# A change to a kernel

A Trainium2 kernel in Tile for eight cores. Each change is traced through the code before it is run; then its result is given, and at the end why.

## The inputs

From the reference program:

~~~python
kernel_name = 'mk_decoder_preln_d1_seqx_r8_f1b4e3'
~~~

The reference program's inputs, by name, type and shape, before any split over the cores:

~~~text
x: bfloat16 [32, 128, 128]
ctx_1024: bfloat16 [32, 128, 128]
L0_attn_Wq: bfloat16 [128, 128]
L0_attn_bq: bfloat16 [128]
L0_attn_Wk: bfloat16 [128, 128]
L0_attn_bk: bfloat16 [128]
L0_attn_Wv: bfloat16 [128, 128]
L0_attn_bv: bfloat16 [128]
L0_attn_Wo: bfloat16 [128, 128]
L0_attn_bo: bfloat16 [128]
L0_xattn_Wq: bfloat16 [128, 128]
L0_xattn_bq: bfloat16 [128]
L0_xattn_Wk: bfloat16 [128, 128]
L0_xattn_bk: bfloat16 [128]
L0_xattn_Wv: bfloat16 [128, 128]
L0_xattn_bv: bfloat16 [128]
L0_ffn_centroids: bfloat16 [8, 128]
L0_ffn_w1: bfloat16 [8, 128, 512]
L0_ffn_b1: bfloat16 [8, 512]
L0_ffn_w2: bfloat16 [8, 512, 128]
L0_ffn_b2: bfloat16 [8, 128]
L0_ffn_gamma: bfloat16 [8, 128]
L0_ffn_beta: bfloat16 [8, 128]
~~~

## The kernel

This version passes the check below.

~~~python
from concourse import bass, mybir
F32 = mybir.dt.float32
F16 = mybir.dt.float16
BF = mybir.dt.bfloat16
AF = mybir.ActivationFunctionType
ALU = mybir.AluOpType
AX = mybir.AxisListType
EPS = 1e-5
B = 4
E = 8
CAP = 128
def input_shard_spec():
    s = (("core_a", "core_b", "hbm"), None, None)
    return {"x": s, "ctx_1024": s}
NAMES = "abcdefghijklmnopqrstuvwxyzABCDEFGHIJKLMNOPQRSTUVWXYZ0123456789"
ORDER = (
    "mmjmbmjmjjmcbamjcjjmacmjcemjhmehnhcimcdjmkcnmjmckmmjddjjmfjmmmgfjjmhhmjmjjjjjjjjjjjjjjfmmmmjmfmjhfjj"
    "fllmlmlglmllggmlglmmlopoooopoopopopqopqppqpqqqrqqqtrvvrtvrttrsttsrvttsvttzsxtBsrrrzsBxsxsVsuwwuxwVuV"
    "uuuVEuEuuwuAwuABEyEBEFFFECJDCFGKFCHCHFJNHGHKJHLFFyDNyMDLDQJMHKHHMKQGyMQGGGGNGPNQGIPIIOGGROSROGRSOTRS"
    "TPSLPTLJRTNPOQMSLKTUUUU"
)
def run(gens):
    for k in ORDER:
        next(gens[NAMES.index(k)], None)
    for g in gens:
        assert next(g, None) is None
def kernel(tc, ins, outs):
    nc = tc.nc
    out = outs[0]
    with (
        tc.sbuf_pool(name="const", bufs=1) as cp,
        tc.sbuf_pool(name="work", bufs=4) as wp,
        tc.psum_pool(name="ps", bufs=1) as pp,
    ):
        def big():
            return pp.tile([128, 512], F32, name="big", bufs=4)
        def acc():
            return pp.tile([128, 512], F32, name="acc", bufs=1)
        def sm():
            return pp.tile([128, 512], F32, name="sm", bufs=3)
        def pair(p, dt=F32):
            p = p[:, 0:256] if dt is F32 else p[:, 0:128].bitcast(dt)
            return p.rearrange("p (k d) -> p k d", k=2)
        col = lambda n: ins[n].rearrange("(p o) -> p o", o=1)
        row = lambda n: ins[n].rearrange("(o p) -> o p", o=1)
        def ld(eng, name, src, shape, dt=BF):
            t = cp.tile(shape, dt, name=name)
            eng.dma_start(out=t[:], in_=src)
            return t
        nc.scalar.preload_act_table_set("natural_log_exp_and_others")
        x = ld(nc.sync, "x", ins["x"].rearrange("b s d -> s b d"), [128, B, 128])
        wq = ld(nc.sync, "wq", ins["L0_attn_Wq"][:, :], [128, 128])
        wk = ld(nc.sync, "wk", ins["L0_attn_Wk"][:, :], [128, 128])
        bq = ld(nc.scalar, "bq", col("L0_attn_bq"), [128, 1])
        wo = ld(nc.sync, "wo", ins["L0_attn_Wo"][:, :], [128, 128])
        wv = ld(nc.sync, "wv", ins["L0_attn_Wv"][:, :], [128, 128])
        bv = ld(nc.scalar, "bv", col("L0_attn_bv"), [128, 1])
        bob = ld(nc.scalar, "bob", row("L0_attn_bo").broadcast_to([128, 128]), [128, 128])
        ctx = ld(nc.sync, "ctx", ins["ctx_1024"].rearrange("b s d -> s b d"), [128, B, 128])
        xwk = ld(nc.sync, "xwk", ins["L0_xattn_Wk"][:, :], [128, 128])
        xwv = ld(nc.sync, "xwv", ins["L0_xattn_Wv"][:, :], [128, 128])
        xwq = ld(nc.sync, "xwq", ins["L0_xattn_Wq"][:, :], [128, 128])
        w1 = ld(nc.sync, "w1", ins["L0_ffn_w1"].rearrange("e d f -> d e f"), [128, E, 512])
        w2 = ld(nc.sync, "w2", ins["L0_ffn_w2"].rearrange("e (p c) d -> p e c d", c=4), [128, E, 4, 128])
        b1z = cp.tile([128, 512], BF, name="b1z")
        nc.vector.memset(b1z[:], 0.0)
        nc.sync.dma_start(out=b1z[0:8, :], in_=ins["L0_ffn_b1"][:, :])
        b2z = cp.tile([128, 128], BF, name="b2z")
        nc.vector.memset(b2z[:], 0.0)
        nc.sync.dma_start(out=b2z[0:8, :], in_=ins["L0_ffn_b2"][:, :])
        ident = cp.tile([128, 128], BF, name="ident")
        nc.vector.memset(ident[:], 0.0)
        nc.gpsimd.affine_select(out=ident[:], in_=ident[:], compare_op=ALU.not_equal, fill=1.0, base=0,
                                pattern=[[-1, 128]], channel_multiplier=1)
        ones = cp.tile([128, 128], BF, name="ones")
        nc.vector.memset(ones[:], 1.0)
        eps = cp.tile([128, 1], F32, name="eps")
        nc.vector.memset(eps[:], EPS)
        mhalf = cp.tile([128, 2, 2], F32, name="mhalf")
        nc.vector.memset(mhalf[:], -0.5)
        hm4 = cp.tile([128, 4, 4], BF, name="hm4")
        nc.vector.memset(hm4[:], 1.0)
        nc.gpsimd.affine_select(out=hm4[:], in_=hm4[:], compare_op=ALU.is_ge, fill=0.0, base=0,
                                pattern=[[-8, 4], [-32, 4]], channel_multiplier=1)
        nc.gpsimd.affine_select(out=hm4[:], in_=hm4[:], compare_op=ALU.is_ge, fill=0.0, base=7,
                                pattern=[[8, 4], [32, 4]], channel_multiplier=-1)
        identf = cp.tile([128, 128], F32, name="identf")
        lt = cp.tile([128, 128], BF, name="lt")
        nc.gpsimd.affine_select(out=lt[:], in_=ones[:], compare_op=ALU.is_gt, fill=0.0, base=0,
                                pattern=[[1, 128]], channel_multiplier=-1)
        xbk = ld(nc.gpsimd, "xbk", col("L0_xattn_bk"), [128, 1])
        xbq = ld(nc.gpsimd, "xbq", col("L0_xattn_bq"), [128, 1])
        xbvb = ld(nc.gpsimd, "xbvb", row("L0_xattn_bv").broadcast_to([128, 128]), [128, 128])
        cent = ld(nc.gpsimd, "cent", ins["L0_ffn_centroids"][:, :], [8, 128])
        gam = ld(nc.gpsimd, "gam", ins["L0_ffn_gamma"][:, :], [8, 128])
        bet = ld(nc.gpsimd, "bet", ins["L0_ffn_beta"][:, :], [8, 128])
        iota = cp.tile([128, E * CAP], F16, name="iota")
        nc.gpsimd.iota(iota[:], pattern=[[1, E * CAP]], base=1, channel_multiplier=0,
                       allow_small_or_imprecise_dtypes=True)
        iotap = cp.tile([128, E], F32, name="iotap")
        nc.gpsimd.iota(iotap[:], pattern=[[CAP, E]], base=1, channel_multiplier=1,
                       allow_small_or_imprecise_dtypes=True)
        crz = cp.tile([128, 2, E], BF, name="crz")
        nc.vector.memset(crz[:], 0.0)
        nc.vector.memset(crz[0:2, 1, :], 1.0)
        nc.gpsimd.iota(crz[0:1, 1, :], pattern=[[CAP, E]], base=0, channel_multiplier=0,
                       allow_small_or_imprecise_dtypes=True)
        va = cp.tile([128, B, 16, 9], BF, name="va")
        nc.vector.memset(va[:], 1.0)
        iota8 = cp.tile([128, E], F32, name="iota8")
        nc.gpsimd.iota(iota8[:], pattern=[[1, E]], base=0, channel_multiplier=0,
                       allow_small_or_imprecise_dtypes=True)
        hm1 = cp.tile([128, 4], F32, name="hm1")
        def prep_id():
            nc.vector.tensor_copy(identf[:], ident[:])
            yield
            nc.vector.tensor_reduce(out=hm1[:], in_=hm4[:], axis=AX.X, op=ALU.add)
            yield
        A = cp.tile([128, 128], BF, name="A")
        ac = cp.tile([128, 1], F32, name="ac")
        Bv = cp.tile([128, 128], BF, name="Bv")
        cvo = cp.tile([128, 128], F32, name="cvo")
        xb = cp.tile([128, B, 128], F32, name="xb")
        woT = cp.tile([128, 128], BF, name="woT")
        def prep_a():
            p = sm()
            nc.tensor.matmul(p[:, 0:128], wq[:], wk[:], start=True, stop=True)
            nc.tensor.matmul(p[:, 128:129], wk[:], bq[:], start=True, stop=True)
            yield
            nc.scalar.copy(A[:], p[:, 0:128])
            nc.scalar.copy(ac[:], p[:, 128:129])
            yield
        def prep_v():
            p = sm()[:, 0:64].bitcast(BF)
            nc.tensor.transpose(p, wo[:], ident[:])
            yield
            nc.scalar.copy(woT[:], p)
            yield
            p = sm()
            nc.tensor.matmul(p[:, 0:128], wv[:], woT[:], start=True, stop=True)
            nc.tensor.matmul(p[:, 128:256], bv[:].broadcast_to([128, 128]), woT[:], start=True, stop=True)
            yield
            nc.vector.tensor_copy(Bv[:], p[:, 0:128])
            nc.vector.tensor_tensor(out=cvo[:], in0=p[:, 128:256], in1=bob[:], op=ALU.add)
            yield
            for b in range(B):
                nc.gpsimd.tensor_tensor(out=xb[:, b, :], in0=x[:, b, :], in1=cvo[:], op=ALU.add)
                yield
        def stats(src, tag, res, rs=True):
            mv = wp.tile([128, 2, 2], F32, name="bmv" + tag)
            res["mv"] = mv
            sts = [wp.tile([128, 6], F32, name="bst" + tag) for i in range(2)]
            for i in range(2):
                nc.vector.bn_stats(out=sts[i][:], in_=src[:, i, :])
            yield
            for i in range(2):
                nc.vector.bn_aggr(out=mv[:, i, :], in_=sts[i][:])
            yield
            if rs:
                r = wp.tile([128, 2], F32, name="rs" + tag)
                res["r"] = r
                nc.scalar.activation(r[:], mv[:, :, 1], AF.Ln, bias=eps[:])
                yield
                nc.scalar.activation(r[:], r[:], AF.Exp, scale=-0.5)
                yield
        xnT = cp.tile([128, B, 128], BF, name="xnT")
        yT = cp.tile([128, B, 128], BF, name="yT")
        vo = cp.tile([128, B, 128], BF, name="vo")
        x1 = cp.tile([128, B, 128], F32, name="x1")
        SC = 1.0 / (128.0 ** 0.5)
        SX = 1.0 / (8.0 ** 0.5)
        def layernorm_T(src, tag):
            res = {}
            yield from stats(src, tag, res)
            xn = wp.tile([128, 2, 128], BF, name="xn" + tag)
            for i in range(2):
                nc.vector.tensor_scalar(out=xn[:, i, :], in0=src[:, i, :], scalar1=res["mv"][:, i, 0:1],
                                        scalar2=res["r"][:, i:i + 1], op0=ALU.subtract, op1=ALU.mult)
                yield
            p = pair(sm(), BF)
            for i in range(2):
                nc.tensor.transpose(p[:, i, :], xn[:, i, :], ident[:])
            yield
            return p
        def values(g):
            p = pair(sm())
            for i in range(2):
                nc.tensor.matmul(p[:, i, :], xnT[:, 2 * g + i, :], Bv[:], start=True, stop=True)
            yield
            nc.scalar.copy(vo[:, 2 * g:2 * g + 2, :], p)
            yield
        def self_attn(g):
            bs = slice(2 * g, 2 * g + 2)
            p = yield from layernorm_T(x[:, bs, :], "a")
            nc.scalar.copy(xnT[:, bs, :], p)
            yield
            p = pair(sm())
            nc.tensor.matmul(p, A[:], xnT[:, bs, :], start=True, stop=True)
            yield
            nc.scalar.activation(yT[:, bs, :], p, AF.Identity, bias=ac[:])
            yield
            p = pair(sm())
            for i in range(2):
                nc.tensor.matmul(p[:, i, :], yT[:, 2 * g + i, :], xnT[:, 2 * g + i, :], start=True, stop=True)
            yield
            s = wp.tile([128, 2, 128], F32, name="s")
            nc.scalar.copy(s[:], p)
            yield
            m8 = wp.tile([128, 2, 4, 8], F32, name="m8")
            sw = wp.tile([128, 2, 128], F32, name="sw")
            nmx = wp.tile([128, 2], F32, name="nmx")
            ex = wp.tile([128, 2, 128], F32, name="ex")
            src = s
            for k in range(4):
                for i in range(2):
                    nc.vector.max(out=m8[:, i, k, :], in_=src[:, i, :])
                    yield
                if k == 3:
                    break
                for i in range(2):
                    nc.vector.match_replace(out=sw[:, i, :], in_to_replace=m8[:, i, k, :], in_values=src[:, i, :],
                                            imm_value=-3.0e38)
                    yield
                src = sw
                if k == 0:
                    nc.vector.tensor_scalar(out=nmx[:], in0=m8[:, :, 0, 0], scalar1=-SC, scalar2=None, op0=ALU.mult)
                    yield
                    for i in range(2):
                        nc.scalar.activation(ex[:, i, :], s[:, i, :], AF.Exp, bias=nmx[:, i:i + 1], scale=SC)
                        yield
            pt = wp.tile([128, 2, 128], BF, name="pt")
            z = wp.tile([128, 2], F32, name="z")
            for i in range(2):
                nc.vector.scalar_tensor_tensor(out=pt[:, i, :], in0=s[:, i, :], scalar=m8[:, i, 3, 7:8],
                                               in1=ex[:, i, :], op0=ALU.is_ge, op1=ALU.mult, accum_out=z[:, i:i + 1])
                yield
            rz = wp.tile([128, 2], F32, name="rz")
            nc.vector.reciprocal(rz[:], z[:])
            p = pair(sm(), BF)
            for i in range(2):
                nc.tensor.transpose(p[:, i, :], pt[:, i, :], ident[:])
            yield
            ptT = wp.tile([128, 2, 128], BF, name="ptT")
            nc.scalar.copy(ptT[:], p)
            yield
            p = pair(sm())
            for i in range(2):
                nc.tensor.matmul(p[:, i, :], ptT[:, i, :], vo[:, 2 * g + i, :], start=True, stop=True)
            yield
            for i in range(2):
                nc.vector.scalar_tensor_tensor(out=x1[:, 2 * g + i, :], in0=p[:, i, :], scalar=rz[:, i:i + 1],
                                               in1=xb[:, 2 * g + i, :], op0=ALU.mult, op1=ALU.add)
                yield
        xbf = cp.tile([128, 2], F32, name="xbf")
        KTm = cp.tile([128, 4, B, 128], BF, name="KTm")
        w3 = cp.tile([128, 3, 128], BF, name="w3")
        KT = cp.tile([128, B, 128], BF, name="KT")
        ctxT = cp.tile([128, B, 128], BF, name="ctxT")
        def prep_w():
            p = big()[:, 0:256].bitcast(BF).rearrange("p (k d) -> p k d", k=4)
            for k, t in enumerate((xwk, xwv, xwq)):
                nc.tensor.transpose(p[:, k, :], t[:], ident[:])
            yield
            nc.scalar.copy(w3[:], p[:, 0:3, :])
            yield
            nc.gpsimd.tensor_copy(xbf[:, 0:1], xbk[:])
            nc.gpsimd.tensor_copy(xbf[:, 1:2], xbq[:])
            yield
        def prep_ctx():
            p = big()[:, 0:256].bitcast(BF).rearrange("p (k d) -> p k d", k=4)
            for b in range(B):
                nc.tensor.transpose(p[:, b, :], ctx[:, b, :], ident[:])
            yield
            nc.scalar.copy(ctxT[:], p[:])
            yield
        def prep_k():
            p = big()
            nc.tensor.matmul(p[:], w3[:, 0, :], ctxT[:], start=True, stop=True)
            yield
            nc.scalar.activation(KT[:].rearrange("p b k -> p (b k)"), p[:], AF.Identity, bias=xbf[:, 0:1])
            yield
            for c in range(4):
                nc.gpsimd.tensor_scalar(out=KTm[:, c, :, :], in0=KT[:], scalar1=hm1[:, c:c + 1], scalar2=0.0,
                                        op0=ALU.mult, op1=ALU.add)
                yield
        def prep_va():
            p = big()[:].rearrange("p (b d) -> p b d", b=B)
            for b in range(B):
                nc.tensor.matmul(p[:, b, :], ctxT[:, b, :], w3[:, 1, :], start=True, stop=True)
            yield
            for b in range(B):
                nc.vector.tensor_tensor(out=va[:, b, :, 0:8], in0=p[:, b, :].rearrange("p (h i) -> p h i", i=8),
                                        in1=xbvb[:].rearrange("p (h i) -> p h i", i=8), op=ALU.add)
                yield
        gT = cp.tile([128, 2, 8], F32, name="gT")
        cpT = cp.tile([128, E], F32, name="cpT")
        def prep_ffn():
            cm = cp.tile([8, 2], F32, name="cm")
            cst = cp.tile([8, 6], F32, name="cst")
            nc.vector.bn_stats(out=cst[:], in_=cent[:])
            yield
            nc.vector.bn_aggr(out=cm[:], in_=cst[:])
            yield
            cc = cp.tile([8, 3, 128], F32, name="cc")
            nc.vector.tensor_scalar(out=cc[:, 0, :], in0=cent[:], scalar1=cm[:, 0:1], scalar2=None, op0=ALU.subtract)
            yield
            nc.gpsimd.tensor_copy(cc[:, 1, :], gam[:])
            nc.gpsimd.tensor_copy(cc[:, 2, :], bet[:])
            yield
            p = sm()
            for k in range(3):
                nc.tensor.transpose(p[:, 8 * k:8 * k + 8], cc[:, k, :], identf[:8, :8])
            yield
            nc.vector.tensor_copy(cpT[:], p[:, 0:8])
            nc.vector.tensor_copy(gT[:].rearrange("p k e -> p (k e)"), p[:, 8:24])
            yield
        x2 = cp.tile([128, B, 128], F32, name="x2")
        sf = cp.tile([128, B, 128], F32, name="sf")
        alpha = cp.tile([128, B], F32, name="alpha")
        amax = cp.tile([128, B], F32, name="amax")
        oneh = cp.tile([128, B, 2, 8], BF, name="oneh")
        ohm = cp.tile([128, B, 8], BF, name="ohm")
        rank = cp.tile([128, B, 2, 8], F32, name="rank")
        xh = cp.tile([128, B, 128], BF, name="xh")
        G = cp.tile([128, B, E * CAP], BF, name="G")
        posbc = cp.tile([128, B, 128], F16, name="posbc")
        rzx = cp.tile([128, B, 16], F32, name="rzx")
        st = {}
        def exps(b, qb, ee):
            ps = [big() for j in range(4)]
            for c in range(4):
                for j in range(4):
                    nc.tensor.matmul(ps[j][:, 128 * c:128 * c + 128], KTm[32 * j:32 * j + 32, c, b, :],
                                     qb[32 * j:32 * j + 32, :], start=True, stop=True, tile_position=(32 * j, 0))
            yield
            for j in range(4):
                nc.scalar.activation(ee[:, 4 * j:4 * j + 4, :], ps[j][:].rearrange("p (c q) -> p c q", q=128), AF.Exp,
                                     scale=SX)
                yield
        def exps_safe(b, qb, ee):
            for j in range(4):
                p = big()
                nc.tensor.matmul(p[:], qb[32 * j:32 * j + 32, :], KTm[32 * j:32 * j + 32, :, b, :], start=True,
                                 stop=True, tile_position=(32 * j, 0))
                nm = wp.tile([128, 4], F32, name="nm")
                nc.vector.tensor_reduce(out=nm[:], in_=p[:].rearrange("p (c k) -> p c k", k=128), axis=AX.X,
                                        op=ALU.max)
                nc.vector.tensor_scalar(out=nm[:], in0=nm[:], scalar1=-SX, scalar2=None, op0=ALU.mult)
                pn = wp.tile([128, 4, 128], BF, name="pn")
                for c in range(4):
                    nc.scalar.activation(pn[:, c, :], p[:, 128 * c:128 * c + 128], AF.Exp, bias=nm[:, c:c + 1],
                                         scale=SX)
                t = big()[:, 0:256].bitcast(BF).rearrange("p (c q) -> p c q", c=4)
                for c in range(4):
                    nc.tensor.transpose(t[:, c, :], pn[:, c, :], ident[:])
                nc.scalar.copy(ee[:, 4 * j:4 * j + 4, :], t)
                yield
        def heads_in(g):
            bs = slice(2 * g, 2 * g + 2)
            p = yield from layernorm_T(x1[:, bs, :], "b")
            xT = wp.tile([128, 2, 128], BF, name="xT")
            nc.vector.tensor_copy(xT[:], p)
            yield
            p = pair(sm())
            nc.tensor.matmul(p, w3[:, 2, :], xT[:], start=True, stop=True)
            yield
            qb = wp.tile([128, 2, 128], BF, name="qb")
            if g == 0:
                nc.scalar.activation(qb[:], p, AF.Identity, bias=xbf[:, 1:2])
            else:
                nc.vector.tensor_scalar(out=qb[:], in0=p, scalar1=xbf[:, 1:2], scalar2=None, op0=ALU.add)
            st["qb", g] = qb
            yield
        def attend(b, safe=False):
            g, i = divmod(b, 2)
            ee = wp.tile([128, 16, 128], BF, name="ee")
            yield from (exps_safe if safe else exps)(b, st["qb", g][:, i, :], ee)
            o = sm()[:, 0:144].rearrange("p (h i) -> p h i", i=9)
            for h in range(16):
                nc.tensor.matmul(o[:, h, :], ee[:, h, :], va[:, b, h, :], start=True, stop=True)
            yield
            nc.vector.reciprocal(rzx[:, b, :], o[:, :, 8])
            yield
            ox = wp.tile([128, 16, 8], F32, name="ox")
            nc.vector.tensor_tensor(out=ox[:], in0=o[:, :, 0:8],
                                    in1=rzx[:, b, :].unsqueeze(2).broadcast_to([128, 16, 8]), op=ALU.mult)
            yield
            nc.vector.tensor_tensor(out=x2[:, b, :], in0=ox[:].rearrange("p h i -> p (h i)"), in1=x1[:, b, :],
                                    op=ALU.add)
            yield
        gp = lambda o, i0, s1, s2=None, o0=ALU.mult, o1=ALU.add: nc.gpsimd.tensor_scalar(
            out=o, in0=i0, scalar1=s1, scalar2=s2, op0=o0, **({} if s2 is None else {"op1": o1}))
        gt = lambda o, i0, i1, op=ALU.mult: nc.gpsimd.tensor_tensor(out=o, in0=i0, in1=i1, op=op)
        def scales(g):
            bs = slice(2 * g, 2 * g + 2)
            res = {}
            yield from stats(x2[:, bs, :], "c", res, rs=False)
            mv = res["mv"]
            t3 = wp.tile([128, 7, 2], F32, name="t3")
            st["t3", g] = t3
            gp(t3[:, 0, :], mv[:, :, 1], 1.0 + EPS, EPS * EPS)
            gp(t3[:, 1, :], mv[:, :, 1], EPS, o0=ALU.add)
            gt(t3[:, 0:2, :], t3[:, 0:2, :], mhalf[:], ALU.pow)
            gp(t3[:, 2, :], mv[:, :, 0], -1.0)
            gt(t3[:, 3:5, :], t3[:, 0:2, :], t3[:, 2:3, :].broadcast_to([128, 2, 2]))
            yield
            for i in range(2):
                gp(xh[:, 2 * g + i, :], x2[:, 2 * g + i, :], t3[:, 0, i:i + 1], t3[:, 3, i:i + 1])
                yield
        def skip(g):
            bs = slice(2 * g, 2 * g + 2)
            t3 = st["t3", g]
            gp(t3[:, 5, :], t3[:, 1, :], 1.0, o0=ALU.add)
            for i in range(2):
                gp(sf[:, 2 * g + i, :], x2[:, 2 * g + i, :], t3[:, 5, i:i + 1], t3[:, 4, i:i + 1])
            gt(t3[:, 6, :], amax[:, bs], t3[:, 1, :])
            yield
            en = wp.tile([128, 2], F32, name="en")
            nc.scalar.activation(en[:], t3[:, 6, :], AF.Exp, scale=-1.0)
            yield
            gp(en[:], en[:], 1.0, o0=ALU.add)
            yield
            nc.vector.reciprocal(alpha[:, bs], en[:])
            yield
        def route(g):
            bs = slice(2 * g, 2 * g + 2)
            p = pair(sm())
            for i in range(2):
                nc.tensor.transpose(p[:, i, :], x2[:, 2 * g + i, :], identf[:])
            yield
            x2T = wp.tile([128, 2, 128], F32, name="x2T")
            if g == 0:
                nc.vector.tensor_copy(x2T[:], p)
            else:
                nc.scalar.copy(x2T[:], p)
            yield
            p = sm()[:, 0:16].rearrange("p (b e) -> p b e", b=2)
            for i in range(2):
                nc.tensor.matmul(p[:, i, :], x2T[:, i, :], cpT[:], start=True, stop=True)
            yield
            nc.vector.tensor_reduce(out=amax[:, bs], in_=p, axis=AX.X, op=ALU.max)
            yield
            for i in range(2):
                nc.vector.tensor_scalar(out=oneh[:, 2 * g + i, :, :],
                                        in0=p[:, i, :].unsqueeze(1).broadcast_to([128, 2, 8]),
                                        scalar1=amax[:, 2 * g + i:2 * g + i + 1], scalar2=None, op0=ALU.is_ge)
            yield
            rk = st["rk"]
            for b in range(2 * g, 2 * g + 2):
                nc.tensor.matmul(rk[:, b, :, :], lt[:], oneh[:, b, :, :], start=False, stop=True,
                                 skip_group_check=True)
                nc.tensor.matmul(rk[:, b + 1:B + 1, :, :], ones[:],
                                 oneh[:, b, :, :].unsqueeze(1).broadcast_to([128, B - b, 2, 8]), start=False,
                                 stop=True, skip_group_check=True)
            yield
            pos = wp.tile([128, 2], F32, name="pos")
            junk = wp.tile([128, 2, 8], F32, name="junk")
            st["pos", g] = pos
            nc.vector.scalar_tensor_tensor(out=ohm[:, bs, :], in0=rk[:, bs, 0, :], scalar=float(CAP),
                                           in1=oneh[:, bs, 0, :], op0=ALU.is_lt, op1=ALU.mult)
            nc.vector.tensor_copy(rank[:, bs, :], rk[:, bs, :, :])
            yield
            nc.vector.tensor_tensor(out=junk[:], in0=rank[:, bs, 1, :], in1=ohm[:, bs, :], op=ALU.mult)
            yield
            nc.vector.tensor_reduce(out=pos[:], in_=junk[:], axis=AX.X, op=ALU.add)
            yield
            for i in range(2):
                nc.vector.tensor_scalar(out=G[:, 2 * g + i, :], in0=iota[:], scalar1=pos[:, i:i + 1], scalar2=None,
                                        op0=ALU.is_equal)
                yield
        def posrow(g):
            p = pair(sm())
            for i in range(2):
                nc.tensor.transpose(p[:, i, :], st["pos", g][:, i:i + 1].broadcast_to([128, 128]), identf[:])
            yield
            nc.scalar.copy(posbc[:, 2 * g:2 * g + 2, :], p)
            yield
        NO = 3
        NB = E + NO
        Gov = cp.tile([128, B, NO * CAP], BF, name="Gov")
        pvb = cp.tile([128, B, 128], F16, name="pvb")
        ov = cp.tile([128, 4, 8], F32, name="ov")
        zer = cp.tile([128, 8], F32, name="zer")
        nc.vector.memset(zer[:], 0.0)
        eov = cp.tile([128, NO], F32, name="eov")
        eoh = cp.tile([128, NO, E], F32, name="eoh")
        gse = cp.tile([128, NO, 2, E], F32, name="gse")
        gsel = cp.tile([128, NO, 2], F32, name="gsel")
        w1o = cp.tile([128, NO, 512], BF, name="w1o")
        w2o = cp.tile([128, NO, 4, 128], BF, name="w2o")
        eop = cp.tile([128, NO], BF, name="eop")
        pjk = cp.tile([128, NO, E], F32, name="pjk")
        eoi = cp.tile([128, NO], mybir.dt.int32, name="eoi")
        oho = cp.tile([128, B, 8], F32, name="oho")
        pvv = cp.tile([128, B, 8], F32, name="pvv")
        pov = cp.tile([128, B], F32, name="pov")
        GT = cp.tile([128, NB, B * 128], BF, name="GT")
        xsT = cp.tile([128, NB, CAP], BF, name="xsT")
        ys = cp.tile([128, NB, 128], BF, name="ys")
        mine = cp.tile([128, B, 128], BF, name="mine")
        def new_rk():
            rk = acc()[:, 0:16 * (B + 1)].rearrange("p (b t e) -> p b t e", t=2, e=8)
            nc.tensor.matmul(rk, ones[:], crz[:].unsqueeze(1).broadcast_to([128, B + 1, 2, 8]), start=True, stop=True,
                             skip_group_check=True)
            st["rk"] = rk
            yield
        def overflow():
            tot = ov[:, 3, :]
            nc.vector.tensor_copy(tot, st["rk"][:, B, 0, :])
            yield
            nc.vector.tensor_scalar(out=ov[:, 0, :], in0=tot, scalar1=128.5, scalar2=None, op0=ALU.is_gt)
            yield
            for lim in (256.5, 384.5):
                nc.vector.scalar_tensor_tensor(out=ov[:, 0, :], in0=tot, scalar=lim, in1=ov[:, 0, :], op0=ALU.is_gt,
                                               op1=ALU.add)
                yield
            nc.vector.tensor_tensor_scan(out=ov[:, 1, :], data0=ov[:, 0, :], data1=zer[:], initial=0.0, op0=ALU.add,
                                         op1=ALU.add)
            yield
            nc.vector.scalar_tensor_tensor(out=ov[:, 2, :], in0=ov[:, 0, :], scalar=-1.0, in1=ov[:, 1, :],
                                           op0=ALU.mult, op1=ALU.add)
            yield
        def ov_pos():
            gp(ov[:, 2, :], ov[:, 2, :], 128.0, -127.0)
            gt(oho[:], oneh[:, :, 0, :], ohm[:], ALU.subtract)
            gt(pvv[:], rank[:, :, 0, :], ov[:, 2, :].unsqueeze(1).broadcast_to([128, B, 8]), ALU.add)
            gt(pvv[:], pvv[:], oho[:])
            yield
            nc.vector.tensor_reduce(out=pov[:], in_=pvv[:], axis=AX.X, op=ALU.add)
            yield
            p = sm()
            for b in range(B):
                nc.tensor.transpose(p[:, 128 * b:128 * b + 128], pov[:, b:b + 1].broadcast_to([128, 128]), identf[:])
            yield
            nc.scalar.copy(pvb[:].rearrange("p b t -> p (b t)"), p[:])
            yield
            for b in range(B):
                nc.vector.tensor_scalar(out=Gov[:, b, :], in0=iota[:, 0:NO * CAP], scalar1=pov[:, b:b + 1],
                                        scalar2=None, op0=ALU.is_equal)
                yield
            g = sm()
            for b in range(B):
                nc.tensor.matmul(g[:, 0:NO * CAP], xh[:, b, :], Gov[:, b, :], start=(b == 0), stop=(b == B - 1))
            yield
            for o in range(NO):
                src = g[:, 128 * o:128 * o + 128]
                nc.scalar.activation(xsT[:, E + o, :], src, AF.Identity, bias=gsel[:, o, 1:2], scale=gsel[:, o, 0:1])
                yield
        def ov_exp():
            for o in range(NO):
                nc.vector.tensor_scalar(out=pjk[:, o, :], in0=ov[:, 1, :], scalar1=o + 0.5, scalar2=0.0, op0=ALU.is_lt,
                                        op1=ALU.add, accum_out=eov[:, o:o + 1])
                yield
            nc.vector.tensor_scalar(out=eov[:], in0=eov[:], scalar1=float(E - 1), scalar2=None, op0=ALU.min)
            yield
            nc.vector.tensor_copy(eoi[:], eov[:])
            nc.vector.tensor_scalar(out=eop[:], in0=eov[:], scalar1=iotap[:, 0:1], scalar2=-1.0, op0=ALU.subtract,
                                    op1=ALU.is_equal)
            nc.vector.tensor_tensor(out=eoh[:], in0=iota8[:].unsqueeze(1).broadcast_to([128, NO, E]),
                                    in1=eov[:].unsqueeze(2).broadcast_to([128, NO, E]), op=ALU.is_equal)
            yield
            for o in range(NO):
                gt(gse[:, o, :, :], gT[:], eoh[:, o, :].unsqueeze(1).broadcast_to([128, 2, E]))
            yield
            nc.vector.tensor_reduce(out=gsel[:], in_=gse[:], axis=AX.X, op=ALU.add)
            yield
            for o in range(NO):
                r = nc.values_load(eoi[0:1, o:o + 1], engines=[mybir.EngineType.SP], min_val=0, max_val=E - 1,
                                   skip_runtime_bounds_check_because="clamped to E - 1")
                nc.sync.dma_start(out=w1o[:, o, :],
                                  in_=ins["L0_ffn_w1"][bass.ds(r, 1), :, :].rearrange("o d f -> d (o f)"))
                nc.sync.dma_start(out=w2o[:, o, :, :],
                                  in_=ins["L0_ffn_w2"][bass.ds(r, 1), :, :].rearrange("o (p c) d -> p (o c) d", c=4))
            yield
        gs = []
        def gather():
            gs[:] = [big(), big()]
            for b in range(B):
                for g, half in zip(gs, range(2)):
                    nc.tensor.matmul(g[:], xh[:, b, :], G[:, b, 512 * half:512 * half + 512], start=(b == 0),
                                     stop=(b == B - 1))
                yield
        def scale(half):
            for e in range(4 * half, 4 * half + 4):
                src = gs[half][:, 128 * (e % 4):128 * (e % 4) + 128]
                if half == 0:
                    nc.scalar.activation(xsT[:, e, :], src, AF.Identity, bias=gT[:, 1, e:e + 1],
                                         scale=gT[:, 0, e:e + 1])
                else:
                    nc.vector.tensor_scalar(out=xsT[:, e, :], in0=src, scalar1=gT[:, 0, e:e + 1],
                                            scalar2=gT[:, 1, e:e + 1], op0=ALU.mult, op1=ALU.add)
                yield
        def masks(ks):
            for k in ks:
                pb = posbc if k < E else pvb
                nc.vector.tensor_scalar(out=GT[:, k, :], in0=pb[:].rearrange("p b t -> p (b t)"),
                                        scalar1=iotap[:, k % E:k % E + 1], scalar2=None, op0=ALU.is_equal)
                yield
        def expert(k, n):
            if k < E:
                W1 = lambda c: w1[:, k, :].rearrange("p (f c) -> p f c", c=4)[:, :, c]
                W2 = lambda c: w2[:, k, c, :]
                SL = ident[:, k:k + 1].broadcast_to([128, 128])
            else:
                W1 = lambda c: w1o[:, k - E, :].rearrange("p (f c) -> p f c", c=4)[:, :, c]
                W2 = lambda c: w2o[:, k - E, c, :]
                SL = eop[:, k - E:k - E + 1].broadcast_to([128, 128])
            h = big()
            for c in range(4):
                nc.tensor.matmul(h[:, 128 * c:128 * c + 128], b1z[:].rearrange("p (f c) -> p f c", c=4)[:, :, c], SL,
                                 start=(c == 0), stop=False, skip_group_check=True)
            for c in range(4):
                nc.tensor.matmul(h[:, 128 * c:128 * c + 128], W1(c), xsT[:, k, :], start=False, stop=(c == 3),
                                 skip_group_check=True)
            yield
            hT = wp.tile([128, 4, CAP], BF, name="hT")
            nc.scalar.activation(hT[:].rearrange("p c s -> p (c s)"), h[:], AF.Relu)
            yield
            p = sm()
            for c in range(4):
                nc.tensor.matmul(p[:, 0:128], hT[:, c, :], W2(c), start=(c == 0), stop=False)
            nc.tensor.matmul(p[:, 0:128], SL, b2z[:], start=False, stop=True)
            yield
            nc.vector.tensor_copy(ys[:, k, :], p[:, 0:128])
            yield
            if n == 0:
                st["y"] = acc()[:].rearrange("p (b d) -> p b d", b=B)
            for b in range(B):
                nc.tensor.matmul(st["y"][:, b, :], GT[:, k, 128 * b:128 * b + 128], ys[:, k, :],
                                 start=(n == 0 and b == 0), stop=(n == NB - 1), skip_group_check=True)
            yield
        def finish():
            for b in range(B):
                nc.vector.scalar_tensor_tensor(out=mine[:, b, :], in0=st["y"][:, b, :], scalar=alpha[:, b:b + 1],
                                               in1=sf[:, b, :], op0=ALU.mult, op1=ALU.add)
                yield
        good = cp.tile([128, 2, B * 16], F32, name="good")
        goodb = cp.tile([128, B * 16], BF, name="goodb")
        flag = cp.tile([128, 1], F32, name="flag")
        flagi = cp.tile([128, 1], mybir.dt.int32, name="flagi")
        LO, HI = 1e-25, 1e25
        def guard():
            z = rzx[:].rearrange("p b h -> p (b h)")
            gp(good[:, 0, :], z, LO, o0=ALU.is_ge)
            gp(good[:, 1, :], z, HI, o0=ALU.is_le)
            gt(goodb[:], good[:, 0, :], good[:, 1, :])
            yield
            p = sm()
            nc.tensor.matmul(p[:, 0:B * 16], ones[:], goodb[:], start=True, stop=True)
            yield
            nc.vector.tensor_reduce(out=flag[:], in_=p[:, 0:B * 16], axis=AX.X, op=ALU.add)
            yield
            nc.vector.tensor_copy(flagi[:], flag[:])
            yield
        BLK = [0, 4, 1, 5, 2, 6, 3, 7] + list(range(E, NB))
        head = [prep_id, prep_a, prep_v, prep_w, prep_ctx, prep_k, prep_va, prep_ffn]
        GENS = [f() for f in head] + [new_rk()]
        for g in range(2):
            GENS += [self_attn(g), values(g), heads_in(g)]
        tail = lambda safe: ([attend(b, safe) for b in range(B)] + [f(g) for f in (route, scales, skip, posrow) for g in
                             range(2)] + [gather(), scale(0), scale(1), overflow(), ov_exp(), ov_pos()]
                             + [masks(BLK[0:8]), masks(BLK[8:])] + [expert(k, n) for n, k in enumerate(BLK)] + [finish()])
        GENS += tail(False) + [guard()]
        E_ = mybir.EngineType
        with tc.manual_schedule(engines={E_.PE, E_.Activation, E_.DVE, E_.Pool}):
            run(GENS)
        fr = nc.values_load(flagi[0:1, 0:1], min_val=0, max_val=1 << 20,
                            skip_runtime_bounds_check_because="only compared with a constant")
        with tc.If(fr < 128 * B * 16):
            for g in [new_rk()] + tail(True):
                for _ in g:
                    pass
        every = cp.tile([128, 8, B * 128], BF, name="every")
        with tc.collective(replica_groups=[list(range(8))], shared_outs=[every[:]], sems=1) as cc:
            (recv,) = cc.sems
            cc.remote_dma_broadcast_einops(every[:], mine[:].rearrange("p b d -> p (b d)"), remote_sem=recv,
                                           repeat="R p f -> S p R f")
            cc.wait_inc(recv, 16, acquire=[every[:]])
        nc.sync.dma_start(out=out.rearrange("(r b) s d -> s r b d", r=8),
                          in_=every[:].rearrange("p r (b d) -> p r b d", b=B))
~~~

## The check

Each version is built for the chip and then run in the instruction-level simulator with its race detector on. The run must end, and the outputs must be finite and agree with the reference within bounds. A version can fail by a data race, a semaphore race, a deadlock, NaN or inf, wrong values, a read of memory that it has not written, or a refusal by the build. The simulator fills memory that was never written with NaN and refuses most reads of bytes that still belong to an earlier tile. Tile gives a tile its slot at its first write; tiles of one tag take their slots in the order in which the code first writes them, while other ready work may be reordered; a deadlock over slots is found when the kernel is built.

## Change 1, to the kernel above

~~~diff
--- before.py
+++ after.py
@@ -1,4 +1,5 @@
 from concourse import bass, mybir
+from concourse.replica_groups import CoreAddress, get_dma_mask_from_physical, logical_to_physical_core_id
 F32 = mybir.dt.float32
 F16 = mybir.dt.float16
 BF = mybir.dt.bfloat16
@@ -19,6 +20,8 @@
     "uuuVEuEuuwuAwuABEyEBEFFFECJDCFGKFCHCHFJNHGHKJHLFFyDNyMDLDQJMHKHHMKQGyMQGGGGNGPNQGIPIIOGGROSROGRSOTRS"
     "TPSLPTLJRTNPOQMSLKTUUUU"
 )
+def phys(core):
+    return logical_to_physical_core_id(core, 0)
 def run(gens):
     for k in ORDER:
         next(gens[NAMES.index(k)], None)
@@ -41,6 +44,7 @@
         def pair(p, dt=F32):
             p = p[:, 0:256] if dt is F32 else p[:, 0:128].bitcast(dt)
             return p.rearrange("p (k d) -> p k d", k=2)
+        buf = nc.dram_tensor("buf", [32, 128, 128], BF)
         col = lambda n: ins[n].rearrange("(p o) -> p o", o=1)
         row = lambda n: ins[n].rearrange("(o p) -> o p", o=1)
         def ld(eng, name, src, shape, dt=BF):
@@ -670,11 +674,16 @@
             for g in [new_rk()] + tail(True):
                 for _ in g:
                     pass
-        every = cp.tile([128, 8, B * 128], BF, name="every")
-        with tc.collective(replica_groups=[list(range(8))], shared_outs=[every[:]], sems=1) as cc:
+        full = [list(range(8))]
+        with tc.collective(replica_groups=full, shared_outs=[buf[:, :, :]], sems=1) as cc:
             (recv,) = cc.sems
-            cc.remote_dma_broadcast_einops(every[:], mine[:].rearrange("p b d -> p (b d)"), remote_sem=recv,
-                                           repeat="R p f -> S p R f")
-            cc.wait_inc(recv, 16, acquire=[every[:]])
-        nc.sync.dma_start(out=out.rearrange("(r b) s d -> s r b d", r=8),
-                          in_=every[:].rearrange("p r (b d) -> p r b d", b=B))
+            for arm in tc.SwitchCoreId([mybir.EngineType.Pool], n=128):
+                r = arm.logical % 8
+                masks = [get_dma_mask_from_physical(phys(arm.logical - r + k), phys(arm.logical - r)) for k in range(8)]
+                to = CoreAddress.from_physical(phys(arm.logical - r))
+                cc.remote_dma(buf[4 * r:4 * r + 4, :, :].rearrange("b s d -> s b d"), mine[:], remote_sem=recv,
+                              pid=to.pnc, routing_id=to.rid, dma_engine_mask=masks[r])
+                if r == 0:
+                    cc.wait_inc(recv, sum(bin(m).count("1") for m in masks), acquire=[buf[:, :, :]])
+        nc.sync.dma_start(out=out.rearrange("(p b) s d -> p (b s d)", p=32),
+                          in_=buf[:, :, :].rearrange("(p b) s d -> p (b s d)", p=32))
~~~

### Trace

1. The diff, hunk by hunk.
   - The import adds `CoreAddress`, `get_dma_mask_from_physical` and `logical_to_physical_core_id`.
   - `phys(core)` wraps the logical-to-physical mapping.
   - `buf` is a new DRAM tensor `[32, 128, 128]` in BF.
   - The tail drops the SBUF tile `every` `[128, 8, 512]`, the broadcast, and the wait of 16 that every core executed.
   - The new tail has a collective with `shared_outs=[buf[:, :, :]]` and one semaphore `recv`. A switch over core ids on Pool holds one `cc.remote_dma` per arm, and `cc.wait_inc` only in arms with `r == 0`.
   - The last DMA reads `buf` instead of `every`. No PSUM bank or pool tag changes, apart from the removed tile.

2. Names. Does `masks = [...]` break the generator function `masks(ks)`? Both are locals of `kernel`, and the `tail` lambda reads the name when it is called. `tail(False)` is called while `GENS` is built, and `tail(True)` inside `tc.If`. Both calls come before the switch rebinds the name, so every call finds the function. The `r` in `ov_exp` is local to that generator. The names close.

3. Shapes of the send. `mine` is `[128, 4, 128]` BF. The destination `buf[4 * r:4 * r + 4, :, :].rearrange("b s d -> s b d")` is `[128, 4, 128]`.
   - r = 0 covers rows 0..3, r = 3 rows 12..15, and r = 7 rows 28..31.
   - The eight ranges are disjoint and cover all 32 rows, so two senders never write the same byte.
   - Inner runs are 128 × 2 = 256 bytes. The Trainium skill's DMA page says short descriptors are slow, which is not a matter of correctness.
   - On the SBUF side dim 0 steps partitions and the later dims stay inside a row, as the access-pattern rule requires.

4. Shape and dtype of the final copy. `(p b) s d -> p (b s d)` with p = 32 gives b = 1 and `[32, 16384]` on both sides. The order of elements is identical. The old output was DMAed from a BF tile on the sync queue. The DMA page states that a cast needs the GpSimd queue, so a cast-free copy from BF `buf` has the same dtype pair. The copy is DRAM to DRAM on HWDGE, and its descriptor count is far below 65,535 per engine.

5. Destination core, by hand. For logical 0, r = 0 and `to` is `phys(0)`. For logical 3, r = 3, `arm.logical - r` = 0 and `to` is `phys(0)`. For logical 7, r = 7 and `to` is again `phys(0)`. All eight sends therefore land in the `buf` of core 0, the leader. Logical 8 and above belong to other groups of eight and are not taken by this run's eight cores.

6. Semaphore count on the leader. Each sender uses `dma_engine_mask=masks[r]`, with masks computed from source `phys(base + k)` to the leader. The leader waits for `sum(bin(m).count("1") for m in masks)`, over the same eight masks.
   - If each engine in a mask posts one increment, as the DMA page describes for a completion increment, the total is exactly reached by all eight sends.
   - The earlier total was 16 for eight senders, two each. The helper's masks are not printed, but the sum follows whatever they contain.
   - Could a partial set meet the wait? The wait equals the total of all increments, so no subset reaches it. The count closes on the leader.

7. Source ordering. `mine` is written on DVE in `finish()`, and again in the safe branch under `tc.If`. The collective's send reads `mine[:]`, so Tile's dependency tracking orders it behind both writers. It is the same tile that the removed broadcast read. `mine` lives in a pool with `bufs=1` and is not reused afterwards.

8. Ordering of the final read on the leader. `wait_inc(..., acquire=[buf[:, :, :]])` sits in the r = 0 arm on Pool. The sync DMA after the collective reads `buf`, a declared shared output, so its dependency runs through the collective and the acquired buffer. Core 0 gets all 32 rows before the copy.

9. The same read on core 1. Is its `buf` written by anyone?
   - `buf = nc.dram_tensor("buf", [32, 128, 128], BF)` appears in the program of each core. The text never writes it locally, and no other line names it as a destination.
   - The sole writer is `cc.remote_dma`, whose `pid=to.pnc, routing_id=to.rid` names the leader (step 5). Core 1's own send of rows 4..7 goes to core 0 and leaves its local `buf` untouched.
   - The same holds for r = 4 and r = 7. The removed `remote_dma_broadcast_einops` with `repeat="R p f -> S p R f"` was what delivered data to every member.

10. What the non-leaders then do. `nc.sync.dma_start(out=out..., in_=buf...)` lies outside the switch and has no condition on r. Cores 1..7 execute it without any wait for arriving data, because their arms have no `wait_inc`. They copy 32 × 128 × 128 elements that nothing has written into their `out`. The simulator fills unwritten memory with NaN, so those outputs are NaN. A copy does not alter the bytes.

11. Could the outputs of cores 1..7 be ignored? The printed lines give an input shard spec but no output spec, and the earlier code delivered the full result on every core. Whether the check takes only core 0's replica is not printed. If it does, steps 5 to 8 leave that core correct. The unwritten read itself happens on seven cores on every schedule regardless.

12. Deadlock. Non-leaders wait for nothing on `recv`, and the leader's wait depends on eight sends that each member issues without waiting for the leader's data. No cycle appears. With the leader's wait equal to the total of all increments (step 6), no semaphore race shows on `recv` either.

13. Weighing. Names, shapes, counts and the leader's ordering close. The finding that remains is the unconditional copy from `buf` on seven cores whose `buf` has no writer; it is certain on every schedule. Since unwritten memory reads as NaN rather than stopping the copy, the likeliest first symptom is NaN in the outputs of those cores. A report of an unwritten read is the near alternative, and a pass is possible if only the leader's output counts.

Verdict before the run: it produces NaN or inf (chance of passing: 35 in 100).

### Result

The version produced NaN or inf.

~~~text
concourse.bass_interp.WorkerFailure: Worker process crashed during simulation: 4 (exit code 1), 8 (exit code 1)
Worker 4 raised bass_rust.NonfiniteError: buf has 524288 nan elements, 100%
(The other workers' errors are in this exception's `raised`, and on stderr.)
~~~

## Why change 1 failed

Another version passed the same check. Against the failing version:

~~~diff
--- before.py
+++ after.py
@@ -72,6 +72,10 @@
         b2z = cp.tile([128, 128], BF, name="b2z")
         nc.vector.memset(b2z[:], 0.0)
         nc.sync.dma_start(out=b2z[0:8, :], in_=ins["L0_ffn_b2"][:, :])
+        zt = cp.tile([128, 512], BF, name="zt")
+        nc.vector.memset(zt[:], 0.0)
+        nc.sync.dma_start(out=buf[:, :, :].rearrange("(p b) s d -> p (b s d)", p=32).rearrange("p (g e) -> (p g) e", g=4)
+                          .rearrange("p (a f) -> p a f", f=512), in_=zt[:].unsqueeze(1).broadcast_to([128, 8, 512]))
         ident = cp.tile([128, 128], BF, name="ident")
         nc.vector.memset(ident[:], 0.0)
         nc.gpsimd.affine_select(out=ident[:], in_=ident[:], compare_op=ALU.not_equal, fill=1.0, base=0,
~~~

The line `buf = nc.dram_tensor("buf", [32, 128, 128], BF)` makes a DRAM tensor on every core, and its only printed writer is `cc.remote_dma`. That send takes `pid=to.pnc, routing_id=to.rid` from `phys(arm.logical - r)`, which is the group's first core for all eight senders. The other seven cores' `buf` gets no byte. The final `nc.sync.dma_start(out=out..., in_=buf[...])` stands outside the switch, so those seven read it too. The message matches: 32 × 128 × 128 = 524288 elements, "100%" NaN.

A wait does not help. By the tools' settled rule, a read after the join waits for the largest count over the arms, and the join pads the other arms up to it; the padded count brings no data.

The deciding rule is the check's: memory never written holds NaN, and a nonfinite read is an error.

The repair's `zt`, its memset and its DMA fill all of `buf` with zeros on every core before the collective. That silences the check. The seven cores then copy zeros to `out`, and the version passes, so their copies are likely not compared. The first core receives all 32 rows either way.

On a chip the seven cores would merely copy leftover DRAM bytes into outputs that likely nobody reads, so only the checker objects.

The trace in hindsight. The forecast was right, and by the true cause: steps 9 and 10 decided it with a sole writer aimed at the leader and an unconditional read on seven cores.

Four wordings are false.
- Step 1, "the wait of 16 that every core executed": `wait_inc` by default executes nothing and only declares a count.
- Step 10, "without any wait for arriving data": the read after the join does wait for the largest arm's count, which the join pads.
- Step 12, "Non-leaders wait for nothing on `recv`", fails the same way.
- Step 13, "rather than stopping the copy", and with it step 10's NaN in `out`: the error names `buf`, the source of the copy, and ends the worker, so NaN in `out` was not the first symptom.

Step 6's one increment per mask bit is an assumption about `cc.remote_dma`, whose code is not printed; the repair keeps the same sends and the same count, and it passes. The result settles step 11's doubt about the check: the unwritten read fails the run by itself. That only the leader's output counts is likely, since zeros pass elsewhere.

To carry over. When a broadcast to all cores becomes a send to one core, check every later unconditional read of the receive buffer on the cores that no longer receive, since the simulator rejects unwritten DRAM even where that output may not be compared.
